# A change to a kernel

A Trainium2 kernel in Tile for eight cores. Each change is traced through the code before it is run; then its result is given, and at the end why.

## The inputs

From the reference program:

~~~python
kernel_name = 'mk_decoder_postln_d1_seqx_r8_4e3a69'
~~~

The reference program's inputs, by name, type and shape, before any split over the cores:

~~~text
x: bfloat16 [64, 128, 128]
ctx_768: bfloat16 [64, 77, 96]
L0_attn_Wq: bfloat16 [128, 128]
L0_attn_bq: bfloat16 [128]
L0_attn_Wk: bfloat16 [128, 128]
L0_attn_bk: bfloat16 [128]
L0_attn_Wv: bfloat16 [128, 128]
L0_attn_bv: bfloat16 [128]
L0_attn_Wo: bfloat16 [128, 128]
L0_attn_bo: bfloat16 [128]
L0_xattn_Wq: bfloat16 [128, 128]
L0_xattn_bq: bfloat16 [128]
L0_xattn_Wk: bfloat16 [96, 128]
L0_xattn_bk: bfloat16 [128]
L0_xattn_Wv: bfloat16 [96, 128]
L0_xattn_bv: bfloat16 [128]
L0_ffn_w_router: bfloat16 [128, 8]
L0_ffn_w_gating: bfloat16 [128, 8]
L0_ffn_w_gate: bfloat16 [8, 128, 512]
L0_ffn_w_up: bfloat16 [8, 128, 512]
L0_ffn_w_down: bfloat16 [8, 512, 128]
~~~

## The kernel

This version passes the check below. Lines that stand in the diff are not repeated here, as marked.

~~~python
from concourse import mybir
import concourse.bass as bass
from concourse.masks import make_identity
BF = mybir.dt.bfloat16
F32 = mybir.dt.float32
ALU = mybir.AluOpType
ACT = mybir.ActivationFunctionType
AX = mybir.AxisListType
ALLC = ("core_a", "core_b", "hbm")
def input_shard_spec():
    return {"x": (ALLC, None, None), "ctx_768": (ALLC, None, None)}
def kernel(tc, ins, outs):
# ... lines 13 to 23 stand in the diff
        tc.sbuf_pool(name="hbuf", bufs=4) as hp,
# ... lines 25 to 45 stand in the diff
        bvx_bc = cp.tile([128, 128], BF, name="bvx_bc")
        nc.sync.dma_start(out=bvx_bc[:], in_=ins["L0_xattn_bv"][:].partition_broadcast(128))
        wr = cp.tile([128, 16], BF, name="wr")
        nc.sync.dma_start(out=wr[:, 0:8], in_=ins["L0_ffn_w_router"][:, :])
        nc.sync.dma_start(out=wr[:, 8:16], in_=ins["L0_ffn_w_gating"][:, :])
# ... lines 51 to 287 stand in the diff
            for b in range(GB):
                T.matmul(py[:, b, :], lhsT=oT[:, b, :], rhs=woT, start=True, stop=True)
            r1 = wp.tile([128, GB, 128], F32, tag="r", name="r1")
            V.tensor_tensor(out=r1[:], in0=py[:], in1=xb[:, bs, :], op=ALU.add)
            x1 = wp.tile([128, GB, 128], BF, tag="x1", name="x1")
            layernorm(r1, x1)
            p = ps("A", [128, GB, 128], BF)
            for b in range(GB):
                T.transpose(p[:, b, :], x1[:, b, :], ident[:])
            x1T = wp.tile([128, GB, 128], BF, tag="x1T", name="x1T")
            S.copy(out=x1T[:], in_=p[:])
            x1b = wp.tile([128, GB, 128], BF, tag="x1b", name="x1b")
            G.tensor_tensor(out=x1b[:], in0=x1[:], in1=bvx_bc[:].unsqueeze(1).to_broadcast([128, GB, 128]), op=ALU.add)
            s2 = ps("A", [128, GB, 77])
# ... lines 302 to 335 stand in the diff
                T.matmul(pr[:, b].rearrange("p a e -> p (a e)"), lhsT=x2T[:, b, :], rhs=wr[:], start=True, stop=True)
            mr = wp.tile([128, GB, 2], F32, tag="mr", name="mr")
# ... lines 338 to 346 stand in the diff
            t1 = wp.tile([128, GB], F32, tag="t1", name="t1")
# ... lines 348 to 389 stand in the diff
~~~

## The check

Each version is built for the chip and then run in the instruction-level simulator with its race detector on. The run must end, and the outputs must be finite and agree with the reference within bounds. A version can fail by a data race, a semaphore race, a deadlock, NaN or inf, wrong values, a read of memory that it has not written, or a refusal by the build. The simulator fills memory that was never written with NaN and refuses most reads of bytes that still belong to an earlier tile. Tile gives a tile its slot at its first write; tiles of one tag take their slots in the order in which the code first writes them, while other ready work may be reordered; a deadlock over slots is found when the kernel is built.

## Change 1, to the kernel above

~~~diff
--- before.py
+++ after.py
@@ -13,11 +13,14 @@
     nc = tc.nc
     V, S, G, T = nc.vector, nc.scalar, nc.gpsimd, nc.tensor
     out = outs[0]
-    NB = 8
-    GB = 4
+    NB, GB, NG = 8, 2, 4
     PADT = 144
     sc1 = 8 ** -0.5
     sc2 = 128 ** -0.5
+    def after(later, earlier):
+        tc.add_manual_dep(later.ins, earlier.ins.name,
+                          mybir.DependencyInfo(mybir.DependencyClass.NoSync, mybir.DependencyReason.DATA),
+                          reason="activation table order")
     with (
         tc.sbuf_pool(name="const", bufs=1) as cp,
         tc.sbuf_pool(name="work", bufs=2) as wp,
@@ -25,21 +28,28 @@
         tc.psum_pool(name="ps", bufs=1) as pp,
         tc.tile_pool(name="dram", bufs=1, space=bass.MemoryType.DRAM) as dp,
     ):
-        def ps(tag, shape, dt=F32, bufs=3, name=None):
-            return pp.tile(shape, dt, tag=tag, bufs=bufs, name=name or tag)
+        BUFS = {"A": 3, "g": 2, "u": 2, "acc": 1}
+        def ps(tag, shape, dt=F32):
+            return pp.tile(shape, dt, tag=tag, bufs=BUFS[tag], name=tag)
         x_sb = cp.tile([128, NB, 128], BF, name="x_sb")
-        nc.sync.dma_start(out=x_sb[:], in_=ins["x"][:].rearrange("b t d -> t b d"))
+        xv = ins["x"][:].rearrange("b t d -> t b d")
+        nc.sync.dma_start(out=x_sb[:, 0:4], in_=xv[:, 0:4])
         wnat = cp.tile([128, 5, 128], BF, name="wnat")
-        for i, n in enumerate(["L0_attn_Wq", "L0_attn_Wk", "L0_attn_Wv", "L0_attn_Wo", "L0_xattn_Wq"]):
-            nc.scalar.dma_start(out=wnat[:, i, :], in_=ins[n][:, :])
+        nc.scalar.dma_start(out=wnat[:, 2, :], in_=ins["L0_attn_Wv"][:, :])
+        nc.sync.dma_start(out=x_sb[:, 4:8], in_=xv[:, 4:8])
+        nc.scalar.dma_start(out=wnat[:, 1, :], in_=ins["L0_attn_Wk"][:, :])
+        nc.sync.dma_start(out=wnat[:, 0, :], in_=ins["L0_attn_Wq"][:, :])
+        cols = cp.tile([128, 3], BF, name="cols")
+        nc.scalar.dma_start(out=cols[:, 0:1], in_=ins["L0_attn_bq"][:].unsqueeze(1))
         ctx_sb = cp.tile([77, NB, 96], BF, name="ctx_sb")
+        nc.sync.dma_start(out=wnat[:, 3, :], in_=ins["L0_attn_Wo"][:, :])
+        nc.sync.dma_start(out=wnat[:, 4, :], in_=ins["L0_xattn_Wq"][:, :])
         nc.sync.dma_start(out=ctx_sb[:], in_=ins["ctx_768"][:].rearrange("b t d -> t b d"))
         wkx = cp.tile([96, 128], BF, name="wkx")
         nc.sync.dma_start(out=wkx[:], in_=ins["L0_xattn_Wk"][:, :])
         wvx = cp.tile([96, 128], BF, name="wvx")
         nc.sync.dma_start(out=wvx[:], in_=ins["L0_xattn_Wv"][:, :])
-        cols = cp.tile([128, 3], BF, name="cols")
-        for i, n in enumerate(["L0_attn_bq", "L0_attn_bv", "L0_xattn_bq"]):
+        for i, n in ((1, "L0_attn_bv"), (2, "L0_xattn_bq")):
             nc.sync.dma_start(out=cols[:, i:i + 1], in_=ins[n][:].unsqueeze(1))
         bo_bc = cp.tile([128, 128], BF, name="bo_bc")
         nc.sync.dma_start(out=bo_bc[:], in_=ins["L0_attn_bo"][:].partition_broadcast(128))
@@ -51,237 +61,239 @@
         wg = cp.tile([128, 8, 512], BF, name="wg")
         wu = cp.tile([128, 8, 512], BF, name="wu")
         wd = cp.tile([128, 8, 4, 128], BF, name="wd")
-        nc.sync.dma_start(out=wg[:], in_=ins["L0_ffn_w_gate"][:].rearrange("e h f -> h e f"))
-        nc.sync.dma_start(out=wu[:], in_=ins["L0_ffn_w_up"][:].rearrange("e h f -> h e f"))
-        nc.sync.dma_start(out=wd[:], in_=ins["L0_ffn_w_down"][:].rearrange("e (c p) h -> p e c h", p=128))
         ident = cp.tile([128, 128], BF, name="ident")
         make_identity(nc, ident[:])
+        perm = cp.tile([128, 3, 3, 16], BF, name="perm")
+        V.memset(perm[:, 2], 0.0)
+        V.tensor_copy(out=perm[:, 0:2], in_=ident[:, 0:96].rearrange("p (c i d) -> p c d i", c=2, d=3))
+        V.tensor_copy(out=perm[:, 2, :, 0:10], in_=ident[:, 96:126].rearrange("p (i d) -> p d i", d=3))
+        V.tensor_copy(out=perm[:, 2, 0:2, 10], in_=ident[:, 126:128])
+        vl = cp.tile([128, 16, 17, 9], BF, name="vl")
+        vb = cp.tile([128, 2, 8, 8, 17 * 9 + 1], BF, name="vb")
+        G.memset(vl[:, :, :, 8:9], 1.0)
         maskh = cp.tile([128, 16], F32, name="maskh")
         G.memset(maskh[:], 1.0)
         G.affine_select(out=maskh[:], in_=maskh[:], compare_op=ALU.is_ge, fill=0.0, base=0,
                         pattern=[[-8, 16]], channel_multiplier=1)
         G.affine_select(out=maskh[:], in_=maskh[:], compare_op=ALU.is_ge, fill=0.0, base=7,
                         pattern=[[8, 16]], channel_multiplier=-1)
-        nhalf = cp.tile([128, 4], F32, name="nhalf")
+        nhalf = cp.tile([128, GB], F32, name="nhalf")
         G.memset(nhalf[:], -0.5)
-        xT = cp.tile([128, NB, 128], BF, name="xT")
-        xA = cp.tile([128, NB, 3, 3, 16], BF, name="xA")
-        V.memset(xA[:, :, 2, :, :], 0.0)
+        G.memset(vb[:].rearrange("p a b c f -> p (a b c f)").bitcast(F32), 0.0)
         QeL = cp.tile([128, NB, 4, 2, 16], BF, name="QeL")
         QoL = cp.tile([128, NB, 4, 2, 16], BF, name="QoL")
         QeA = cp.tile([128, 36, 2, 16], BF, name="QeA")
         QoA = cp.tile([128, 36, 2, 16], BF, name="QoA")
-        for q in (QeL, QoL, QeA, QoA):
-            G.memset(q[:], 0.0)
+        V.memset(QeL[:, :, :, 1, :], 0.0)
+        V.memset(QoL[:, :, :, 0, :], 0.0)
+        V.memset(QeA[:, :, 1, :], 0.0)
+        V.memset(QoA[:, :, 0, :], 0.0)
         Kbd = cp.tile([128, 16, NB, PADT], BF, name="Kbd")
         for b in range(NB):
             G.memset(Kbd[:, :, b, 128:PADT], 0.0)
-        vbl = cp.tile([128, 2, 8, 8, 72], BF, name="vbl")
-        vba = cp.tile([128, 2, 8, 8, 82], BF, name="vba")
-        G.memset(vbl[:].bitcast(F32), 0.0)
-        G.memset(vba[:].bitcast(F32), 0.0)
-        PTe = cp.tile([128, 9, 2, 4, 2, 16], BF, name="PTe")
-        PTo = cp.tile([128, 9, 2, 4, 2, 16], BF, name="PTo")
-        V.memset(PTe[:].bitcast(F32), 0.0)
-        V.memset(PTo[:].bitcast(F32), 0.0)
+        NS = 6
+        PTe = cp.tile([128, NS, 2, 4, 2, 16], BF, name="PTe")
+        PTo = cp.tile([128, NS, 2, 4, 2, 16], BF, name="PTo")
+        G.memset(PTe[:, :, :, :, 1, :], 0.0)
+        G.memset(PTo[:, :, :, :, 0, :], 0.0)
+        xT = cp.tile([128, NB, 128], BF, name="xT")
+        xA = cp.tile([128, NB * PADT], BF, name="xA")
         wT = cp.tile([128, 5, 128], BF, name="wT")
-        for i in range(5):
-            p = ps("A", [128, 128], BF)
-            T.transpose(p[:], wnat[:, i, :], ident[:])
-            V.tensor_copy(out=wT[:, i, :], in_=p[:])
         wqT, wkT, wvT, woT, wqxT = [wT[:, i, :] for i in range(5)]
-        for g in range(2):
-            p = ps("A", [128, GB, 128], BF)
-            for b in range(GB):
-                T.transpose(p[:, b, :], x_sb[:, g * GB + b, :], ident[:])
-            bs = slice(g * GB, (g + 1) * GB)
-            V.tensor_copy(out=xT[:, bs, :], in_=p[:])
-            for c in range(2):
-                S.copy(out=xA[:, bs, c], in_=xT[:, bs, 48 * c:48 * c + 48].rearrange("p b (i d) -> p b d i", d=3))
-            S.copy(out=xA[:, bs, 2, :, 0:10], in_=xT[:, bs, 96:126].rearrange("p b (i d) -> p b d i", d=3))
-            S.copy(out=xA[:, bs, 2, 0:2, 10], in_=xT[:, bs, 126:128])
+        pf = perm[:].rearrange("p c d i -> p (c d i)")
+        def xtrans(g4):
+            p = ps("A", [128, 4, 128], BF)
+            for b in range(4):
+                T.transpose(p[:, b, :], x_sb[:, 4 * g4 + b, :], ident[:])
+            V.tensor_copy(out=xT[:, 4 * g4:4 * g4 + 4, :], in_=p[:])
+            for b0 in (4 * g4, 4 * g4 + 2):
+                p = ps("u", [128, 2, PADT])
+                for b in range(2):
+                    T.matmul(p[:, b, :], lhsT=x_sb[:, b0 + b, :], rhs=pf, start=True, stop=True)
+                S.copy(out=xA[:, b0 * PADT:(b0 + 2) * PADT], in_=p[:].rearrange("p b t -> p (b t)"))
+        def wtrans(lst):
+            p = ps("A", [128, len(lst), 128], BF)
+            for j, i in enumerate(lst):
+                T.transpose(p[:, j, :], wnat[:, i, :], ident[:])
+            V.tensor_copy(out=wT[:, lst[0]:lst[-1] + 1, :], in_=p[:])
+        xtrans(0)
+        wtrans([1, 2])
+        SL = {}
+        for b in range(8):
+            SL[("L", b)] = b if b < 4 else 9 + b - 4
+        for t in range(9):
+            SL[("A", t)] = 4 + t if t < 5 else 13 + t - 5
+        def vproj(q):
+            lst = [("L", 4 * q + i) for i in range(4)]
+            pv = ps("A", [128, 4, 128])
+            for j, (_, b) in enumerate(lst):
+                T.matmul(pv[:, j, :], lhsT=xT[:, b, :], rhs=wvT, start=True, stop=True)
+            s0 = SL[lst[0]]
+            S.copy(out=vl[:, :, s0:s0 + 4, 0:8], in_=pv[:].rearrange("p t (h d) -> p h t d", h=16))
+            for t0, t1 in (((0, 4), (4, 5)) if q == 0 else ((5, 9),)):
+                pv = ps("u", [128, 4, 128])
+                for t in range(t0, t1):
+                    T.matmul(pv[:, t - t0, :], lhsT=xA[:, 128 * t:128 * t + 128], rhs=wvT, start=True, stop=True)
+                s0 = SL[("A", t0)]
+                S.copy(out=vl[:, :, s0:s0 + t1 - t0, 0:8],
+                       in_=pv[:, 0:t1 - t0].rearrange("p t (h d) -> p h t d", h=16))
+            s0, s1 = (0, 9) if q == 0 else (9, 17)
+            f = slice(9 * s0, 9 * s1)
+            dv = dp.tile([8, 16, 16, 9 * (s1 - s0)], BF, name=f"dv{q}")
+            nc.sync.dma_start(out=dv[:].rearrange("c k h f -> (c k) h f"),
+                              in_=vl[:].rearrange("p h s d -> p h (s d)")[:, :, f])
+            for h in range(16):
+                hf, h8 = divmod(h, 8)
+                eng = nc.sync if h % 2 == 0 else nc.gpsimd
+                eng.dma_start(out=vb[16 * h8:16 * h8 + 16, hf, h8, :, f],
+                              in_=dv[:, :, h, :].rearrange("c k f -> k c f"))
+        def kproj(q):
+            bs = slice(4 * q, 4 * q + 4)
+            pk = ps("A", [128, 4, 128])
+            T.matmul(pk[:], lhsT=wkT, rhs=xT[:, bs, :], start=True, stop=True)
+            ksb = wp.tile([128, 4, 128], BF, tag="ksb", name="ksb")
+            V.tensor_copy(out=ksb[:], in_=pk[:])
+            for h in range(16):
+                if h % 3 == 2:
+                    S.activation(out=Kbd[:, h, bs, 0:128], in_=ksb[:], func=ACT.Copy, scale=maskh[:, h:h + 1])
+                else:
+                    V.tensor_scalar(out=Kbd[:, h, bs, 0:128], in0=ksb[:], scalar1=maskh[:, h:h + 1],
+                                    scalar2=None, op0=ALU.mult)
+        def qproj(q):
+            bs = slice(4 * q, 4 * q + 4)
+            pq = ps("A", [128, 4, 4, 2, 16])
+            T.matmul(pq[:], lhsT=wqT, rhs=xT[:, bs, :], start=True, stop=True)
+            V.tensor_scalar(out=QeL[:, bs, :, 0, :], in0=pq[:, :, :, 0, :], scalar1=cols[:, 0:1], scalar2=None, op0=ALU.add)
+            S.activation(out=QoL[:, bs, :, 1, :], in_=pq[:, :, :, 1, :], func=ACT.Identity, bias=cols[:, 0:1])
+            for hh in range(2):
+                m0 = q * 18 + hh * 9
+                pq = ps("u", [128, 9, 2, 16])
+                T.matmul(pq[:], lhsT=wqT, rhs=xA[:, m0 * 32:m0 * 32 + 288], start=True, stop=True)
+                V.tensor_scalar(out=QeA[:, m0:m0 + 9, 0, :], in0=pq[:, :, 0, :], scalar1=cols[:, 0:1], scalar2=None, op0=ALU.add)
+                S.activation(out=QoA[:, m0:m0 + 9, 1, :], in_=pq[:, :, 1, :], func=ACT.Identity, bias=cols[:, 0:1])
+        vproj(0)
+        wtrans([0])
+        kproj(0)
+        qproj(0)
+        xtrans(1)
+        wtrans([3, 4])
         bv2 = cp.tile([128, 128], BF, name="bv2")
         V.tensor_scalar(out=bv2[:], in0=cols[:, 1:2].to_broadcast([128, 128]), scalar1=2.0, scalar2=None, op0=ALU.mult)
         pb = ps("A", [128, 128])
         T.matmul(pb[:], lhsT=bv2[:], rhs=woT, start=True, stop=True)
-        bof = cp.tile([128, 128], F32, name="bof")
+        bof = cp.tile([128, 128], BF, name="bof")
         V.tensor_tensor(out=bof[:], in0=pb[:], in1=bo_bc[:], op=ALU.add)
         xb = cp.tile([128, NB, 128], BF, name="xb")
-        V.tensor_tensor(out=xb[:], in0=x_sb[:], in1=bof[:].unsqueeze(1).to_broadcast([128, NB, 128]), op=ALU.add)
-        xAf = xA[:].rearrange("p b c d i -> p (b c d i)")
-        vl = cp.tile([128, 16, 8, 9], BF, name="vl")
-        va = cp.tile([128, 16, 9, 9], BF, name="va")
-        G.memset(vl[:], 1.0)
-        G.memset(va[:], 1.0)
-        for g in range(2):
-            bs = slice(g * GB, (g + 1) * GB)
-            pv = ps("A", [128, GB, 128])
-            for b in range(GB):
-                T.matmul(pv[:, b, :], lhsT=xT[:, g * GB + b, :], rhs=wvT, start=True, stop=True)
-            S.copy(out=vl[:, :, bs, 0:8], in_=pv[:].rearrange("p b (h d) -> p h b d", h=16))
-        for t0, t1 in ((0, 4), (4, 8), (8, 9)):
-            pv = ps("A", [128, 4, 128])
-            for t in range(t0, t1):
-                T.matmul(pv[:, t - t0, :], lhsT=xAf[:, 128 * t:128 * t + 128], rhs=wvT, start=True, stop=True)
-            S.copy(out=va[:, :, t0:t1, 0:8], in_=pv[:, 0:t1 - t0].rearrange("p t (h d) -> p h t d", h=16))
-        dvl = dp.tile([8, 16, 16, 72], BF, name="dvl")
-        dva = dp.tile([8, 16, 16, 81], BF, name="dva")
-        nc.gpsimd.dma_start(out=dvl[:].rearrange("c k h f -> (c k) h f"), in_=vl[:].rearrange("p h b d -> p h (b d)"))
-        nc.gpsimd.dma_start(out=dva[:].rearrange("c k h f -> (c k) h f"), in_=va[:].rearrange("p h t d -> p h (t d)"))
-        for h in range(16):
-            hf, h8 = divmod(h, 8)
-            eng = nc.sync if h % 2 == 0 else nc.gpsimd
-            eng.dma_start(out=vbl[16 * h8:16 * h8 + 16, hf, h8, :, :], in_=dvl[:, :, h, :].rearrange("c k f -> k c f"))
-            eng.dma_start(out=vba[16 * h8:16 * h8 + 16, hf, h8, :, 0:81], in_=dva[:, :, h, :].rearrange("c k f -> k c f"))
-        for g in range(2):
-            bs = slice(g * GB, (g + 1) * GB)
-            pq = ps("A", [128, GB, 4, 2, 16])
-            T.matmul(pq[:], lhsT=wqT, rhs=xT[:, bs, :], start=True, stop=True)
-            for par, Q in ((0, QeL), (1, QoL)):
-                V.tensor_scalar(out=Q[:, bs, :, par, :], in0=pq[:, :, :, par, :],
-                                scalar1=cols[:, 0:1], scalar2=None, op0=ALU.add)
-            for hh in range(2):
-                m0 = g * 18 + hh * 9
-                pq = ps("A", [128, 9, 2, 16])
-                T.matmul(pq[:], lhsT=wqT, rhs=xAf[:, m0 * 32:m0 * 32 + 288], start=True, stop=True)
-                for par, Q in ((0, QeA), (1, QoA)):
-                    V.tensor_scalar(out=Q[:, m0:m0 + 9, par, :], in0=pq[:, :, par, :],
-                                    scalar1=cols[:, 0:1], scalar2=None, op0=ALU.add)
-            pk = ps("A", [128, GB, 128])
-            T.matmul(pk[:], lhsT=wkT, rhs=xT[:, bs, :], start=True, stop=True)
-            ksb = wp.tile([128, GB, 128], BF, tag="ksb", name="ksb")
-            S.copy(out=ksb[:], in_=pk[:])
-            for h in range(16):
-                V.tensor_scalar(out=Kbd[:, h, bs, 0:128], in0=ksb[:], scalar1=maskh[:, h:h + 1],
-                                scalar2=None, op0=ALU.mult)
+        G.tensor_tensor(out=xb[:], in0=x_sb[:], in1=bof[:].unsqueeze(1).to_broadcast([128, NB, 128]), op=ALU.add)
+        osb = cp.tile([128, 17, 16, 8], BF, name="osb")
+        exps = []
+        def chunk(kind, t, j):
+            if kind == "L":
+                return t, slice(16 * j, 16 * j + 16)
+            b, a = divmod(8 * t + j, 9)
+            c, d = divmod(a, 3)
+            return b, slice(48 * c + d, 48 * c + d + 46, 3)
+        slot_ctr = [0]
+        def unit(tl):
+            n = len(tl)
+            sp = ps("g", [128, 2, 16, 16])
+            for j, (kind, t) in enumerate(tl):
+                for cg in range(4):
+                    o = sp[32 * cg:32 * cg + 32, j, :, :]
+                    for par in range(2):
+                        b0, ts = chunk(kind, t, 2 * cg + par)
+                        q = (QeL, QoL)[par][:, t, cg] if kind == "L" else (QeA, QoA)[par][:, 4 * t + cg]
+                        T.matmul(o, lhsT=q.rearrange("p a i -> p (a i)"), rhs=Kbd[:, :, b0, ts],
+                                 start=j == 0 and par == 0, stop=True, skip_group_check=True)
+            mx = wp.tile([128, 2, 16], BF, tag="mx", name="mx")
+            with nc.allow_low_precision(reason="row max rounded to bf16"):
+                V.tensor_reduce(out=mx[:, 0:n], in_=sp[:, 0:n], axis=AX.X, op=ALU.max, negate=True)
+            T.matmul(sp[:, 0:n], lhsT=ident[:], rhs=mx[:, 0:n].unsqueeze(3).to_broadcast([128, n, 16, 16]),
+                     start=False, stop=True, skip_group_check=True)
+            pe = wp.tile([128, 2, 16, 16], BF, tag="pe", name="pe")
+            exps.append(S.activation(out=pe[:, 0:n], in_=sp[:, 0:n], func=ACT.Exp, scale=sc1))
+            pt = ps("u", [128, 2, 2, 4, 2, 16], BF)
+            for j in range(n):
+                for hf in range(2):
+                    T.transpose(pt[:, j, hf].rearrange("p c a i -> p (c a i)"),
+                                pe[:, j, 8 * hf:8 * hf + 8, :].rearrange("p h k -> p (h k)"), ident[:])
+            s0 = slot_ctr[0]
+            slot_ctr[0] = (s0 + 2) % NS
+            S.copy(out=PTe[:, s0:s0 + n, :, :, 0, :], in_=pt[:, 0:n, :, :, 0, :])
+            V.tensor_copy(out=PTo[:, s0:s0 + n, :, :, 1, :], in_=pt[:, 0:n, :, :, 1, :])
+            po = ps("A", [128, 2, 16, 9])
+            for j, (kind, t) in enumerate(tl):
+                v0 = SL[(kind, t)] * 9
+                for hf in range(2):
+                    for cg in range(4):
+                        o = po[32 * cg:32 * cg + 32, j, 8 * hf:8 * hf + 8, :]
+                        for par in range(2):
+                            T.matmul(o, lhsT=(PTe, PTo)[par][:, s0 + j, hf, cg].rearrange("p a i -> p (a i)"),
+                                     rhs=vb[:, hf, :, 2 * cg + par, v0:v0 + 9], start=par == 0, stop=par == 1)
+            rc = wp.tile([128, 2, 16], F32, tag="rc", name="rc")
+            V.reciprocal(out=rc[:, 0:n], in_=po[:, 0:n, :, 8])
+            for j, (kind, t) in enumerate(tl):
+                o0 = t if kind == "L" else 8 + t
+                if n == 2 and j == 0:
+                    V.tensor_tensor(out=osb[:, o0:o0 + 2], in0=po[:, :, :, 0:8],
+                                    in1=rc[:].unsqueeze(3).to_broadcast([128, 2, 16, 8]), op=ALU.mult)
+                elif n == 1:
+                    V.tensor_tensor(out=osb[:, o0], in0=po[:, 0, :, 0:8],
+                                    in1=rc[:, 0].unsqueeze(2).to_broadcast([128, 16, 8]), op=ALU.mult)
         ctxT = cp.tile([96, NB, 77], BF, name="ctxT")
         kxT = cp.tile([128, NB, 77], BF, name="kxT")
         Mx = cp.tile([128, NB, 77], BF, name="Mx")
-        vx = cp.tile([77, NB, 128], BF, name="vx")
+        vx = cp.tile([77, NB, 129], BF, name="vx")
+        G.memset(vx[:, :, 128:129], 1.0)
         bqx = cp.tile([128, 128], BF, name="bqx")
-        V.tensor_copy(out=bqx[:], in_=cols[:, 2:3].to_broadcast([128, 128]))
-        for g in range(2):
-            bs = slice(g * GB, (g + 1) * GB)
-            p = ps("A", [96, GB, 128], BF)
-            for b in range(GB):
-                T.transpose(p[:, b, 0:77], ctx_sb[:, g * GB + b, :], ident[0:77, 0:77])
-            V.tensor_copy(out=ctxT[:, bs, :], in_=p[:, :, 0:77])
-            p2 = ps("A", [128, GB, 77])
+        def xpre(q):
+            bs = slice(4 * q, 4 * q + 4)
+            p = ps("A", [96, 4, 128], BF)
+            for b in range(4):
+                T.transpose(p[:, b, 0:77], ctx_sb[:, 4 * q + b, :], ident[0:77, 0:77])
+            S.copy(out=ctxT[:, bs, :], in_=p[:, :, 0:77])
+            p2 = ps("A", [128, 4, 77])
             T.matmul(p2[:], lhsT=wkx[:], rhs=ctxT[:, bs, :], start=True, stop=True)
             S.copy(out=kxT[:, bs, :], in_=p2[:])
-            p3 = ps("A", [128, GB, 77])
+            p3 = ps("A", [128, 4, 77])
             T.matmul(p3[:], lhsT=wqxT, rhs=kxT[:, bs, :], start=True, stop=True)
             S.copy(out=Mx[:, bs, :], in_=p3[:])
-            p4 = ps("A", [77, GB, 128])
-            for b in range(GB):
-                T.matmul(p4[:, b, :], lhsT=ctxT[:, g * GB + b, :], rhs=wvx[:], start=True, stop=True)
-            S.copy(out=vx[:, bs, :], in_=p4[:])
-        def layernorm(r, dst):
-            st = wp.tile([128, GB, 6], F32, tag="st", name="st")
-            mv = wp.tile([128, GB, 2], F32, tag="mv", name="mv")
+            p4 = ps("A", [77, 4, 128])
+            for b in range(4):
+                T.matmul(p4[:, b, :], lhsT=ctxT[:, 4 * q + b, :], rhs=wvx[:], start=True, stop=True)
+            S.copy(out=vx[:, bs, 0:128], in_=p4[:])
+        def layernorm(r, dst, tg=""):
+            st = wp.tile([128, GB, 6], F32, tag=tg + "st", name="st")
+            mv = wp.tile([128, GB, 2], F32, tag=tg + "mv", name="mv")
             for b in range(GB):
                 V.bn_stats(out=st[:, b, :], in_=r[:, b, :])
             for b in range(GB):
                 V.bn_aggr(out=mv[:, b, :], in_=st[:, b, :])
-            ve = wp.tile([128, GB], F32, tag="ve", name="ve")
+            ve = wp.tile([128, GB], F32, tag=tg + "ve", name="ve")
             V.tensor_scalar(out=ve[:], in0=mv[:, :, 1], scalar1=1e-5, scalar2=None, op0=ALU.add)
-            rs = wp.tile([128, GB], F32, tag="rs", name="rs")
+            rs = wp.tile([128, GB], F32, tag=tg + "rs", name="rs")
             G.tensor_tensor(out=rs[:], in0=ve[:], in1=nhalf[:], op=ALU.pow)
             for b in range(GB):
                 V.tensor_scalar(out=dst[:, b, :], in0=r[:, b, :], scalar1=mv[:, b, 0:1], scalar2=rs[:, b:b + 1],
                                 op0=ALU.subtract, op1=ALU.mult)
-        every = [cp.tile([128, 8, GB, 128], BF, name=f"every{g}") for g in range(1)] * 2
-        xout = cp.tile([128, NB, 128], BF, name="xout")
-        for g in range(2):
+        x2s, x2Ts, xes, ex = {}, {}, {}, {}
+        def chain(g):
             bs = slice(g * GB, (g + 1) * GB)
-            tiles = []
-            for bl in range(GB):
-                tiles.append(("L", g * GB + bl, 0, 128))
-            for t in range(9):
-                lo, hi = max(8 * t, 36 * g), min(8 * t + 8, 36 * g + 36)
-                if lo < hi:
-                    tiles.append(("A", t, 16 * (lo - 8 * t), 16 * (hi - 8 * t)))
-            def chunk(kind, t, j):
-                if kind == "L":
-                    return t, slice(16 * j, 16 * j + 16)
-                b, a = divmod(8 * t + j, 9)
-                c, d = divmod(a, 3)
-                return b, slice(48 * c + d, 48 * c + d + 46, 3)
-            osb = wp.tile([128, 9, 16, 8], BF, tag="osb", name="osb", bufs=1)
-            units = [tiles[0:2], tiles[2:4]]
-            rest = tiles[4:]
-            full = [x for x in rest if x[3] - x[2] == 128]
-            part = [x for x in rest if x[3] - x[2] < 128]
-            units += [full[0:2], full[2:4], part]
-            slot = 0
-            slots = {}
-            for tl in units:
-                n_t = len(tl)
-                R = slice(tl[0][2], tl[0][3])
-                rows = R.stop - R.start
-                C = slice(R.start // 32, R.stop // 32)
-                sp = ps("A", [128, 2, 16, 16])
-                for j, (kind, t, r0, r1) in enumerate(tl):
-                    for cg in range(C.start, C.stop):
-                        o = sp[32 * cg:32 * cg + 32, j, :, :]
-                        for par in range(2):
-                            b0, ts = chunk(kind, t, 2 * cg + par)
-                            if kind == "L":
-                                q = (QeL, QoL)[par][:, t, cg]
-                            else:
-                                q = (QeA, QoA)[par][:, 4 * t + cg]
-                            T.matmul(o, lhsT=q.rearrange("p a i -> p (a i)"), rhs=Kbd[:, :, b0, ts],
-                                     start=par == 0, stop=par == 1)
-                mx = wp.tile([128, 2, 16], F32, tag="mx", name="mx")
-                V.tensor_reduce(out=mx[R, 0:n_t], in_=sp[R, 0:n_t], axis=AX.X, op=ALU.max)
-                sm = wp.tile([128, 2, 16, 16], BF, tag="sm", name="sm")
-                V.tensor_tensor(out=sm[R, 0:n_t], in0=sp[R, 0:n_t],
-                                in1=mx[R, 0:n_t].unsqueeze(3).to_broadcast([rows, n_t, 16, 16]), op=ALU.subtract)
-                pe = wp.tile([128, 2, 16, 16], BF, tag="pe", name="pe")
-                S.activation(out=pe[R, 0:n_t], in_=sm[R, 0:n_t], func=ACT.Exp, scale=sc1)
-                pt = ps("A", [128, 2, 2, 4, 2, 16], BF)
-                for j in range(n_t):
-                    for hf in range(2):
-                        T.transpose(pt[:, j, hf, C].rearrange("p c a i -> p (c a i)"),
-                                    pe[R, j, 8 * hf:8 * hf + 8, :].rearrange("p h k -> p (h k)"), ident[R, R])
-                for j in range(n_t):
-                    gs = slot + j
-                    S.copy(out=PTe[:, gs, :, C, 0, :], in_=pt[:, j, :, C, 0, :])
-                    V.tensor_copy(out=PTo[:, gs, :, C, 1, :], in_=pt[:, j, :, C, 1, :])
-                op_ = ps("A", [128, 2, 16, 9])
-                for j, (kind, t, r0, r1) in enumerate(tl):
-                    gs = slot + j
-                    for hf in range(2):
-                        for cg in range(C.start, C.stop):
-                            o = op_[32 * cg:32 * cg + 32, j, 8 * hf:8 * hf + 8, :]
-                            for par in range(2):
-                                vb = vbl if kind == "L" else vba
-                                T.matmul(o, lhsT=(PTe, PTo)[par][:, gs, hf, cg].rearrange("p a i -> p (a i)"),
-                                         rhs=vb[:, hf, :, 2 * cg + par, t * 9:t * 9 + 9],
-                                         start=par == 0, stop=par == 1)
-                rc = wp.tile([128, 2, 16], F32, tag="rc", name="rc")
-                V.reciprocal(out=rc[R, 0:n_t], in_=op_[R, 0:n_t, :, 8])
-                V.tensor_tensor(out=osb[R, slot:slot + n_t], in0=op_[R, 0:n_t, :, 0:8],
-                                in1=rc[R, 0:n_t].unsqueeze(3).to_broadcast([rows, n_t, 16, 8]), op=ALU.mult)
-                for j in range(n_t):
-                    slots[tl[j][:2]] = slot + j
-                slot += n_t
             po = ps("A", [128, GB, 128])
             first = True
             for bl in range(GB):
-                T.matmul(po[:, bl, :], lhsT=osb[:, slots[("L", g * GB + bl)]].rearrange("p h d -> p (h d)"),
+                T.matmul(po[:, bl, :], lhsT=osb[:, g * GB + bl].rearrange("p h d -> p (h d)"),
                          rhs=ident[:], start=first, stop=True, skip_group_check=True)
                 first = False
-            for n in range(36 * g, 36 * g + 36):
+            for n in range(18 * g, 18 * g + 18):
                 b, a = divmod(n, 9)
                 c, d = divmod(a, 3)
                 t, j = divmod(n, 8)
                 nq = 16 if c < 2 else (11 if d < 2 else 10)
                 st = 48 * c + d
-                kind, _, r0, r1 = [x for x in tiles if x[:2] == ("A", t)][0]
                 T.matmul(po[:, b - g * GB, st:st + 3 * (nq - 1) + 1:3],
-                         lhsT=osb[r0:r1, slots[("A", t)]].rearrange("p h d -> p (h d)"),
-                         rhs=ident[r0:r1, 16 * j:16 * j + nq], start=False, stop=True, skip_group_check=True)
+                         lhsT=osb[:, 8 + t].rearrange("p h d -> p (h d)"),
+                         rhs=ident[:, 16 * j:16 * j + nq], start=False, stop=True, skip_group_check=True)
             oT = wp.tile([128, GB, 128], BF, tag="oT", name="oT")
             S.copy(out=oT[:], in_=po[:])
             py = ps("A", [128, GB, 128])
@@ -302,34 +314,34 @@
             T.matmul(s2[:], lhsT=bqx[:], rhs=kxT[:, bs, :], start=True, stop=False, skip_group_check=True)
             for b in range(GB):
                 T.matmul(s2[:, b, :], lhsT=x1T[:, b, :], rhs=Mx[:, g * GB + b, :], start=False, stop=True, skip_group_check=True)
-            m2 = wp.tile([128, GB], F32, tag="m2", name="m2")
-            V.tensor_reduce(out=m2[:], in_=s2[:], axis=AX.X, op=ALU.max)
-            s2m = wp.tile([128, GB, 77], F32, tag="s2m", name="s2m")
-            V.tensor_tensor(out=s2m[:], in0=s2[:], in1=m2[:].unsqueeze(2).to_broadcast([128, GB, 77]), op=ALU.subtract)
+            m2 = wp.tile([128, GB], BF, tag="m2", name="m2")
+            with nc.allow_low_precision(reason="row max rounded to bf16"):
+                V.tensor_reduce(out=m2[:], in_=s2[:], axis=AX.X, op=ALU.max, negate=True)
+            T.matmul(s2[:], lhsT=ident[:], rhs=m2[:].unsqueeze(2).to_broadcast([128, GB, 77]),
+                     start=False, stop=True, skip_group_check=True)
+            yield
             p2e = wp.tile([128, GB, 77], BF, tag="p2e", name="p2e")
-            S.activation(out=p2e[:], in_=s2m[:], func=ACT.Exp, scale=sc2)
-            su2 = wp.tile([128, GB], F32, tag="su2", name="su2")
-            V.tensor_reduce(out=su2[:], in_=p2e[:], axis=AX.X, op=ALU.add)
-            rc2 = wp.tile([128, GB], F32, tag="rc2", name="rc2")
-            V.reciprocal(out=rc2[:], in_=su2[:])
+            e1 = S.activation(out=p2e[:], in_=s2[:], func=ACT.Exp, scale=sc2)
             p = ps("A", [77, GB, 128], BF)
             for b in range(GB):
                 T.transpose(p[:, b, :], p2e[:, b, :], ident[:])
             p2T = wp.tile([77, GB, 128], BF, tag="p2T", name="p2T")
             S.copy(out=p2T[:], in_=p[:])
-            po2 = ps("A", [128, GB, 128])
+            po2 = ps("A", [128, GB, 129])
             for b in range(GB):
                 T.matmul(po2[:, b, :], lhsT=p2T[:, b, :], rhs=vx[:, g * GB + b, :], start=True, stop=True)
+            rc2 = wp.tile([128, GB], F32, tag="rc2", name="rc2")
+            V.reciprocal(out=rc2[:], in_=po2[:, :, 128])
             r2 = wp.tile([128, GB, 128], F32, tag="r", name="r2")
             for b in range(GB):
-                V.scalar_tensor_tensor(out=r2[:, b, :], in0=po2[:, b, :], scalar=rc2[:, b:b + 1], in1=x1b[:, b, :],
+                V.scalar_tensor_tensor(out=r2[:, b, :], in0=po2[:, b, 0:128], scalar=rc2[:, b:b + 1], in1=x1b[:, b, :],
                                        op0=ALU.mult, op1=ALU.add)
-            x2 = wp.tile([128, GB, 128], BF, tag="x2", name="x2")
+            x2 = wp.tile([128, GB, 128], BF, tag="x2", name="x2", bufs=4)
             layernorm(r2, x2)
             p = ps("A", [128, GB, 128], BF)
             for b in range(GB):
                 T.transpose(p[:, b, :], x2[:, b, :], ident[:])
-            x2T = wp.tile([128, GB, 128], BF, tag="x2T", name="x2T")
+            x2T = wp.tile([128, GB, 128], BF, tag="x2T", name="x2T", bufs=4)
             S.copy(out=x2T[:], in_=p[:])
             pr = ps("A", [128, GB, 2, 8])
             for b in range(GB):
@@ -338,9 +350,10 @@
             V.tensor_reduce(out=mr[:], in_=pr[:], axis=AX.X, op=ALU.max)
             lr = wp.tile([128, GB, 2, 8], F32, tag="lr", name="lr")
             V.tensor_tensor(out=lr[:], in0=pr[:], in1=mr[:].unsqueeze(3).to_broadcast([128, GB, 2, 8]), op=ALU.subtract)
+            yield
             er = wp.tile([128, 3, GB, 8], F32, tag="er", name="er")
             S.activation(out=er[:, 0], in_=lr[:, :, 0, :], func=ACT.Exp)
-            S.activation(out=er[:, 1], in_=lr[:, :, 1, :], func=ACT.Exp, scale=10.0)
+            e2 = S.activation(out=er[:, 1], in_=lr[:, :, 1, :], func=ACT.Exp, scale=10.0)
             V.tensor_tensor(out=er[:, 2], in0=er[:, 0], in1=er[:, 1], op=ALU.mult)
             sr = wp.tile([128, 3, GB], F32, tag="sr", name="sr")
             V.tensor_reduce(out=sr[:], in_=er[:], axis=AX.X, op=ALU.add)
@@ -348,42 +361,108 @@
             V.tensor_tensor(out=t1[:], in0=sr[:, 0], in1=sr[:, 1], op=ALU.mult)
             V.scalar_tensor_tensor(out=t1[:], in0=t1[:], scalar=1e-9, in1=sr[:, 2], op0=ALU.mult, op1=ALU.add)
             V.reciprocal(out=t1[:], in_=t1[:])
-            cw = wp.tile([128, GB, 8], F32, tag="cw", name="cw")
-            V.tensor_tensor(out=cw[:], in0=er[:, 2], in1=t1[:].unsqueeze(2).to_broadcast([128, GB, 8]), op=ALU.mult)
-            xe = wp.tile([128, 8, GB, 128], BF, tag="xe", name="xe", bufs=1)
-            for b in range(GB):
-                dg = wp.tile([128, 8, 128], BF, tag="dg", name="dg")
-                for e in range(8):
-                    V.tensor_scalar(out=dg[:, e, :], in0=ident[:], scalar1=cw[:, b, e:e + 1], scalar2=None, op0=ALU.mult)
-                for e4 in range(2):
-                    p = ps("A", [128, 4, 128])
-                    T.matmul(p[:], lhsT=x2[:, b, :], rhs=dg[:, 4 * e4:4 * e4 + 4, :], start=True, stop=True)
-                    S.copy(out=xe[:, 4 * e4:4 * e4 + 4, b, :], in_=p[:])
-            acc = ps("acc", [128, GB, 128], bufs=1)
+            cw = wp.tile([128, 8, GB], BF, tag="cw", name="cw")
+            V.tensor_tensor(out=cw[:].rearrange("p e b -> p b e"), in0=er[:, 2],
+                            in1=t1[:].unsqueeze(2).to_broadcast([128, GB, 8]), op=ALU.mult)
+            pc = ps("A", [16, 128], BF)
+            T.transpose(pc[:], cw[:].rearrange("p e b -> p (e b)"), ident[:])
+            cwT = wp.tile([16, 128], BF, tag="cwT", name="cwT")
+            V.tensor_copy(out=cwT[:], in_=pc[:])
+            dcw = dp.tile([16, 128], BF, name=f"dcw{g}")
+            nc.sync.dma_start(out=dcw[:], in_=cwT[:])
+            cwb = wp.tile([128, 8, GB * 128], BF, tag="cwb", name="cwb", bufs=1)
+            nc.sync.dma_start(out=cwb[:].rearrange("p e t -> p (e t)"),
+                              in_=dcw[:].rearrange("r t -> (r t)").partition_broadcast(128))
+            xe = wp.tile([128, 8, GB * 128], BF, tag="xe", name="xe", bufs=3)
+            x2f = x2T[:].rearrange("p b t -> p (b t)")
+            for e in range(8):
+                eng = V if e < 3 else G
+                eng.tensor_tensor(out=xe[:, e, :], in0=x2f, in1=cwb[:, e, :], op=ALU.mult)
+            x2s[g], x2Ts[g], xes[g] = x2, x2f, xe
+            ex[g] = (e1, e2)
+        xout = cp.tile([128, NB, 128], BF, name="xout")
+        every = [cp.tile([128, 8, GB, 128], BF, name=f"every{g}") for g in range(2)]
+        silus = []
+        def ffn(g):
+            acc = ps("acc", [128, GB, 128])
             first = True
+            x2f, xe, x2 = x2Ts[g], xes[g], x2s[g]
             for e in range(8):
-                for c in range(4):
-                    fs = slice(128 * c, 128 * c + 128)
-                    pg = ps("g", [128, 512], bufs=2)
-                    T.matmul(pg[:], lhsT=wg[:, e, fs], rhs=x2T[:], start=True, stop=True)
-                    pu = ps("u", [128, 512], bufs=2)
-                    T.matmul(pu[:], lhsT=wu[:, e, fs], rhs=xe[:, e], start=True, stop=True)
-                    sg = hp.tile([128, 512], BF, tag="sg", name="sg")
-                    S.activation(out=sg[:], in_=pg[:], func=ACT.Silu)
-                    hT = hp.tile([128, GB, 128], BF, tag="hT", name="hT")
-                    V.tensor_tensor(out=hT[:].rearrange("p b t -> p (b t)"), in0=pu[:], in1=sg[:], op=ALU.mult)
-                    for b in range(GB):
-                        T.matmul(acc[:, b, :], lhsT=hT[:, b, :], rhs=wd[:, e, c, :], start=first, stop=True,
-                                 skip_group_check=True)
-                        first = False
-            r3 = wp.tile([128, GB, 128], F32, tag="r", name="r3")
+                for c2 in range(2):
+                    pg = ps("g", [128, 2, 256])
+                    pu = ps("u", [128, 2, 256])
+                    for k in range(2):
+                        fs = slice(128 * (2 * c2 + k), 128 * (2 * c2 + k) + 128)
+                        T.matmul(pg[:, k, :], lhsT=wg[:, e, fs], rhs=x2f, start=True, stop=True)
+                    for k in range(2):
+                        fs = slice(128 * (2 * c2 + k), 128 * (2 * c2 + k) + 128)
+                        T.matmul(pu[:, k, :], lhsT=wu[:, e, fs], rhs=xe[:, e, :], start=True, stop=True)
+                    sg = hp.tile([128, 2, 256], BF, tag="sg", name="sg")
+                    silus.append(S.activation(out=sg[:], in_=pg[:], func=ACT.Silu))
+                    hT = hp.tile([128, 2, GB, 128], BF, tag="hT", name="hT")
+                    V.tensor_tensor(out=hT[:].rearrange("p k b t -> p (k b t)"), in0=pu[:].rearrange("p k t -> p (k t)"),
+                                    in1=sg[:].rearrange("p k t -> p (k t)"), op=ALU.mult)
+                    for k in range(2):
+                        for b in range(GB):
+                            T.matmul(acc[:, b, :], lhsT=hT[:, k, b, :], rhs=wd[:, e, 2 * c2 + k, :], start=first,
+                                     stop=True, skip_group_check=True)
+                            first = False
+                    yield
+            bs = slice(g * GB, (g + 1) * GB)
+            r3 = wp.tile([128, GB, 128], F32, tag="r3", name="r3")
             V.tensor_tensor(out=r3[:], in0=acc[:], in1=x2[:], op=ALU.add)
-            layernorm(r3, xout[:, bs, :])
-            with tc.collective(replica_groups=[list(range(8))], shared_outs=[every[g][:]], sems=1) as cc:
+            layernorm(r3, xout[:, bs, :], "f")
+            ev = every[g % 2]
+            with tc.collective(replica_groups=[list(range(8))], shared_outs=[ev[:]], sems=1) as cc:
                 (recv,) = cc.sems
                 cc.remote_dma_broadcast_einops(
-                    every[g][:].rearrange("p r b d -> p r (b d)"), xout[:, bs, :].rearrange("p b d -> p (b d)"),
+                    ev[:].rearrange("p r b d -> p r (b d)"), xout[:, bs, :].rearrange("p b d -> p (b d)"),
                     remote_sem=recv, repeat="R p f -> S p R f")
-                cc.wait_inc(recv, 16, acquire=[every[g][:]])
+                cc.wait_inc(recv, 16, acquire=[ev[:]])
             for r in range(8):
-                nc.sync.dma_start(out=out[r * 8 + g * GB:r * 8 + g * GB + GB].rearrange("b t d -> t b d"), in_=every[g][:, r])
+                nc.sync.dma_start(out=out[r * 8 + g * GB:r * 8 + g * GB + GB].rearrange("b t d -> t b d"), in_=ev[:, r])
+        def run(gen):
+            for _ in gen:
+                pass
+        def adv(gen):
+            next(gen)
+        unit([("L", 0), ("L", 1)])
+        unit([("A", 0), ("A", 1)])
+        unit([("A", 2)])
+        V.tensor_copy(out=bqx[:], in_=cols[:, 2:3].to_broadcast([128, 128]))
+        xpre(0)
+        run(chain(0))
+        vproj(1)
+        kproj(1)
+        qproj(1)
+        for e in range(0, 8, 2):
+            nc.sync.dma_start(out=wg[:, e:e + 2], in_=ins["L0_ffn_w_gate"][e:e + 2].rearrange("e h f -> h e f"))
+            nc.sync.dma_start(out=wu[:, e:e + 2], in_=ins["L0_ffn_w_up"][e:e + 2].rearrange("e h f -> h e f"))
+            nc.sync.dma_start(out=wd[:, e:e + 2], in_=ins["L0_ffn_w_down"][e:e + 2].rearrange("e (c p) h -> p e c h", p=128))
+        unit([("L", 2), ("L", 3)])
+        unit([("A", 3), ("A", 4)])
+        xpre(1)
+        run(chain(1))
+        for k in (2, 3):
+            unit([("L", 2 * k), ("L", 2 * k + 1)])
+            unit([("A", 2 * k + 1), ("A", 2 * k + 2)])
+        c2, c3 = chain(2), chain(3)
+        f0 = ffn(0)
+        adv(c2), adv(c3)
+        k1, k2 = 4, 11
+        for _ in range(k1 + 1):
+            adv(f0)
+        adv(c2), adv(c3)
+        for _ in range(k2 - k1):
+            adv(f0)
+        run(c2), run(c3)
+        run(f0)
+        for g in range(1, NG):
+            run(ffn(g))
+        for e in [ex[0][1], ex[1][1]] + exps:
+            after(silus[0], e)
+        for e1, e2 in (ex[2], ex[3]):
+            after(e1, silus[k1])
+            after(silus[k1 + 1], e1)
+            after(e2, silus[k2])
+            after(silus[k2 + 1], e2)
~~~

### Trace

1. The diff in order, without judgement.
   - Header: `NB, GB, NG = 8, 2, 4`, and a helper `after` that adds NoSync edges.
   - PSUM: `BUFS` gives A 3, g 2, u 2, acc 1. Loads are re-split over the two queues.
   - Constants: `perm` is new. `vl` (17 slots) and `vb` replace the split V buffers. The Q and PT zeroing is split, and PT keeps 6 slots.
   - `xA` becomes flat `[128, NB * PADT]`, and its memset is removed.
   - Projections become `xtrans`, `wtrans`, `vproj`, `kproj`, `qproj`, called per half.
   - `unit` subtracts the row maximum with an identity matmul in PSUM. `osb` holds 17 tiles.
   - `chain` and `ffn` are generators. `xe` has 3 slots, `cwb` 1, and `dcw` is a DRAM bounce.
   - The tail interleaves chains 2 and 3 with `ffn(0)`, then adds manual edges.

2. Space. In PSUM, 3+2+2+1 = 8 banks, and the largest tiles (`sp`, `pv`, `pg`) take 2048 bytes, one bank each. In SBUF the constants sum to about 156,000 bytes, with `vb` at 39,424 and `Kbd` at 36,864. The work pool adds about 34,000 and `hbuf` 8,192, which makes roughly 198,000. The Trainium skill gives about 208 KiB usable, 212,992 bytes, so more than 5 KiB remains.

3. `perm` and the zeroing. `V.memset(perm[:, 2], 0.0)` covers the third block, and the copies fill blocks 0 and 1 and the 32 useful columns of block 2 (30 + 2), so all 144 columns have values. The `vb` bitcast covers 2·8·8·154 = 19,712 bf16, an even count. Per partition row the slots use 17·9 = 153 of 154 elements. `QeL` is zeroed at index 1 and written at index 0; `QoL` the reverse. Every byte of these four layouts has a writer.

4. `xtrans(0)`. With `g4 = 0`, `xT[:, 0:4]` is written. The inner loop takes `b0 = 0` and `b0 = 2`, and `S.copy(out=xA[:, b0 * PADT:(b0 + 2) * PADT], ...)` writes columns 0..287 and 288..575. After this call `xA` is written in 0..575 only. Columns 576..1151 belong to `xtrans(1)` (`b0` = 4 and 6).

5. Call order as printed: `xtrans(0)`, `wtrans([1, 2])`, `vproj(0)`, `wtrans([0])`, `kproj(0)`, `qproj(0)`, then `xtrans(1)`. Between steps 4 and `vproj(0)` only `wT` slots 1 and 2 change. `wvT` is slot 2, so the right operand is ready.

6. `vproj(0)`. The local part uses `xT` batches 0..3, all written. The loop `for t0, t1 in (((0, 4), (4, 5)) if q == 0 else ((5, 9),))` follows. First pass, t = 0..3: `lhsT=xA[:, 128 * t:128 * t + 128]` reads columns 0..511, all written. Second pass, t = 4: columns 512..639. Does anything write 576..639 first? The only writers of `xA` are the `S.copy` lines inside `xtrans`, and the one covering 576..863 is in `xtrans(1)`, traced later. The old `V.memset(xA[:, :, 2, :, :], 0.0)` is gone, and in any case would not have supplied these values.

7. Could the scheduler bring `xtrans(1)` forward and save the read? Tile derives dependencies from access history in traced order. The matmul reads 576..639 before the copy that writes them, so the copy carries a write-after-read dependence on the matmul and is held behind it. The read therefore meets bytes that no instruction wrote, on every schedule. `xA` lives in the `bufs=1` constant pool, and its partial write has already given it its slot, so the build need not object.

8. What the read yields. Stationary columns 64..127 are unwritten on 128 partitions, so `pv[64:128, 0, :]` would be NaN under the simulator's fill if the read were let through. `S.copy` would put it in `vl` slot `SL[("A", 4)]` = 8. `dv0` covers slots 0..8 and would carry it to `vb`. The second half handles `(5, 9)` only, so tile A4 is never projected again, and `unit([("A", 3), ("A", 4)])` would consume it. The NaN would be a consequence; the first event is the read.

9. The Q side for comparison: `qproj(0)` has `m0` = 0 and 9, reading `xA` columns 0..287 and 288..575, inside what exists. `qproj(1)` takes 576..1151 after `xtrans(1)`. Only the V tile crosses the half boundary early.

10. `unit` accumulation. In each 32-partition quadrant, `start=j == 0 and par == 0` clears the bank's bits once. j = 1, par 0 then meets clear bits and overwrites, and par 1 adds. The Trainium skill's PSUM page states exactly this clear-then-overwrite behaviour for disjoint columns. The identity matmul with `start=False` adds the negated maximum onto set bits. For n = 1 only `0:1` is read, so j = 1 is not touched.

11. First attention tiles: A0..A2 reach chunk index 23, batch 2, inside `kproj(0)`'s batches 0..3, with Q indices to 11 of 18. A3 and A4 come after the second half. PT slots go 0, 2, 4, 0; a reuse is ordered by tile tracking.

12. `xe` slots: can chain 3 deadlock? Its write is the fourth on 3 slots and needs chain 0's tile, which `f0`'s last 4 of 16 trips still read. Those trips use g, u, acc, sg and hT, and nothing from chain 3 except the edge `after(silus[k2 + 1], e2)`, whose `e2` precedes the `xe` write. `run(f0)` stands later in code but may be scheduled ahead, so no cycle appears. During the yields, chains 2 and 3 hold two `A` banks for `s2`, leaving one to turn over.

13. Weighing: legality, space and slots show no definite fault. Certain on every schedule is the matmul for t = 4 in `vproj(0)`, which reads `xA[:, 576:640]` before `xtrans(1)` writes it. NaN in later buffers would follow only if that read were let through. The forecast is a failure as a read of never-written memory, with a NaN report as the nearest alternative.

Verdict before the run: it reads memory that it has not written, or goes out of bounds (chance of passing: 4 in 100).

### Result

The version read memory that it had not written, or went out of bounds.

~~~text
concourse.bass_interp.WorkerFailure: Worker process crashed during simulation: 1 (exit code 1), 2 (exit code 1), 3 (exit code 1), 4 (exit code 1), 5 (exit code 1), 6 (exit code 1), 7 (exit code 1), 8 (exit code 1)
Worker 1 raised RuntimeError: Attempt to read data for sbuf tensor xA_179 (id: 32) accessed memory that's partially uninitialized
(The other workers' errors are in this exception's `raised`, and on stderr.)
~~~

## Trying a fix

Step 6 found this fault: tensor `xA` in the message is the one whose columns 576..639 `vproj(0)` reads for t = 4 before `xtrans(1)`. Tile A4 must move, with its slot and the `dv` boundary, to the second half, which still precedes its consumer.

~~~diff
--- before.py
+++ after.py
@@ -121,7 +121,7 @@
         SL = {}
         for b in range(8):
-            SL[("L", b)] = b if b < 4 else 9 + b - 4
+            SL[("L", b)] = b if b < 4 else 8 + b - 4
         for t in range(9):
-            SL[("A", t)] = 4 + t if t < 5 else 13 + t - 5
+            SL[("A", t)] = 4 + t if t < 4 else 12 + t - 4
         def vproj(q):
             lst = [("L", 4 * q + i) for i in range(4)]
@@ -131,5 +131,5 @@
             s0 = SL[lst[0]]
             S.copy(out=vl[:, :, s0:s0 + 4, 0:8], in_=pv[:].rearrange("p t (h d) -> p h t d", h=16))
-            for t0, t1 in (((0, 4), (4, 5)) if q == 0 else ((5, 9),)):
+            for t0, t1 in (((0, 4),) if q == 0 else ((4, 8), (8, 9))):
                 pv = ps("u", [128, 4, 128])
                 for t in range(t0, t1):
@@ -138,5 +138,5 @@
                 S.copy(out=vl[:, :, s0:s0 + t1 - t0, 0:8],
                        in_=pv[:, 0:t1 - t0].rearrange("p t (h d) -> p h t d", h=16))
-            s0, s1 = (0, 9) if q == 0 else (9, 17)
+            s0, s1 = (0, 8) if q == 0 else (8, 17)
             f = slice(9 * s0, 9 * s1)
             dv = dp.tile([8, 16, 16, 9 * (s1 - s0)], BF, name=f"dv{q}")
~~~

The first half now reads `xA` columns 0..511 and fills slots 0..7; the second fills 8..16, so all 17 slots are written once before their DMA. `unit` with A3 and A4 follows `vproj(1)`, and no tile grows. What may still show is something later in the simulated run that the early read hid: a data race, a semaphore race, NaN or wrong values. None has a definite cause in the code, so a pass is likelier. Chance of passing: 77 in 100.

The patched version passed the check.

The run confirms that tile A4 and its slot fit the second half and that none of the risks in the forecast broke the check; the patched version was not run on a chip. The patch cures the fault and gives up only the early projection of A4. "Tile A4 must move" is too strict: `xtrans(1)` placed before `vproj(0)` would also write the columns first (not run). "No tile grows" is false: `dv1` goes from 72 to 81 elements in its last dimension, as `dv0` falls from 81 to 72.

## Why change 1 failed

The rule, from the stated check, is that a version can fail by a read of memory that it has not written. The earlier passing kernel was protected because it filled all of `xA`, by its memset of the third block and the copies in its `for g in range(2)` loop, before any V projection.

A chip would be harmed too (not run): the code would project whatever SBUF held as V for tile A4's rows 64 to 127, which belong to batch 4, and never project them again.

The trace in hindsight. The forecast was right, for the right cause; step 6 decided it, with step 7 closing the reordering escape.

False steps. Step 1, "PT keeps 6 slots": the earlier `PTe` had 9, and `NS = 6` is new. Step 2, work pool "about 34,000": its tiles sum to about 36,000, for a total near 200,000; the margin over 5 KiB stands. Step 12, "During the yields, chains 2 and 3 hold two `A` banks for `s2`": this holds at the first yield only; before the second, `p2e` has consumed `s2`.

The runs settle that the build found no deadlock or space fault. The patched version keeps the `xe`, `s2` and silu-edge lines weighed in step 12, and passed in the simulator.

To carry over. When a whole-tensor preparation is split into halves, compare the exact column range that each trip of every consumer reads with what the code has written by then, especially where 128-column tiles do not divide the 576-column half.
